# A change to a kernel

A Trainium2 kernel in raw Bass. Each change is traced through the code before it is run; then its result is given, and at the end why.

## The inputs

From the reference program:

~~~python
kernel_name = 'mk_xattn_ffn_d1_seqx_r4_99e47b'
~~~

The reference program's inputs, by name, type and shape:

~~~text
x: float32 [8, 512, 256]
ctx_512: float32 [8, 1024, 128]
L0_xattn_Wk: float32 [256, 256]
L0_xattn_bk: float32 [256]
L0_xattn_Wq: float32 [256, 256]
L0_xattn_bq: float32 [256]
L0_xattn_Wv: float32 [256, 256]
L0_xattn_bv: float32 [256]
L0_xattn_Wck: float32 [128, 256]
L0_xattn_bck: float32 [256]
L0_xattn_Wcq: float32 [256, 256]
L0_xattn_bcq: float32 [256]
L0_xattn_Wcv: float32 [128, 256]
L0_xattn_bcv: float32 [256]
L0_xattn_Wp: float32 [256, 256]
L0_xattn_bp: float32 [256]
L0_ffn_gate_w: float32 [8, 256]
L0_ffn_ln_gamma: float32 [256]
L0_ffn_ln_beta: float32 [256]
L0_ffn_fc1s: float32 [8, 1024, 256]
L0_ffn_b1s: float32 [8, 1024]
L0_ffn_fc2s: float32 [8, 256, 1024]
L0_ffn_b2s: float32 [8, 256]
~~~

## The kernel

This version passes the check below. Parts that the changes do not touch are left out, as marked.

~~~python
import itertools
from collections import namedtuple
from contextlib import ExitStack
import concourse.bass as bass
from concourse import mybir
F32 = mybir.dt.float32
F32R = mybir.dt.float32r
BF16 = mybir.dt.bfloat16
I32 = mybir.dt.int32
U32 = mybir.dt.uint32
ALU = mybir.AluOpType
ACT = mybir.ActivationFunctionType
AX = mybir.AxisListType
P = 128
H, D = 16, 16
UH = 4
# ... lines 17 to 21 left out
SIDES = 2
SIDE = P // SIDES
MAX_ROWS = SIDE - SHIFT_ROWS
# ... lines 25 to 27 left out
LOWEST = -3e38
# ... lines 29 to 35 left out
SCORE_BANKS = 3
RING = 4
BANKS = SCORE_BANKS + RING
# ... lines 39 to 41 left out
PROJ_PIECES = ("proj0", "proj1")
# ... lines 43 to 45 left out
Q_COLS, K_COLS = 1024, 1536
# ... lines 47 to 78 left out
ALONE = PROLOGUE.index(("v", 0))
UNWEIGHTED = 2
WARM_UP = 6
PIECE_EVERY = 5
def piece_beside(a):
    n = ALONE + a // PIECE_EVERY
# ... lines 85 to 90 stand in the diff
def copies(names):
    return sum(is_copied(name) for name in names)
def prologue_piece(n):
    name, half = PROLOGUE[n]
    return Piece(name, half, 0, 0, n, copies([name for name, _ in PROLOGUE[:n + 1]]))
def earlier(b, first, count):
    n = count([name for name, _ in PROLOGUE])
    if not first:
        n = n + count([p[2] for p in pieces(True, False)]) + (b - 1) * count([p[2] for p in pieces(False, False)])
# ... lines 100 to 161 left out
    return turns[k], False
MAX_ORDER = [(kind, SIDES * pair + side, t, chunk)
             for pair in range(UH // SIDES) for t in range(4)
# ... lines 165 to 171 stand in the diff
    NT = T // P
    NC_T = TC // P
    E = w["fc1s"].shape[0]
    assert T == 512 and C == 2 * P and CC == P and NC_T == CROSS_IT and NT == SELF_ITS + 1
    with ExitStack() as stack:
        def sb(name, shape, dt=F32):
            return stack.enter_context(nc.sbuf_tensor(name, shape, dt))
        def ps(name, shape):
            return stack.enter_context(nc.psum_tensor(name, shape, F32))
        def sem(name):
            return stack.enter_context(nc.semaphore(name))
# ... lines 183 to 186 left out
        x_sb = sb("x_sb", [P, NT, C])
# ... lines 188 to 191 left out
        w_q = sb("w_q", [P, KT, C]); w_k = sb("w_k", [P, KT, C]); w_v = sb("w_v", [P, KT, C])
        w_cq = sb("w_cq", [P, KT, C]); w_p = sb("w_p", [P, KT, C])
        w_ck = sb("w_ck", [P, C]); w_cv = sb("w_cv", [P, C])
        bias = sb("bias", [P, 4, 2])
        bias_v = sb("bias_v", [P, 3, KT])
        bias_p = sb("bias_p", [P, C])
        gateT = sb("gateT", [P, KT, E])
        u_sb = sb("u_sb", [P, 2, T])
        y_sb = sb("y_sb", [P, NT, C])
# ... lines 201 to 208 stand in the diff
        mean_var = sb("mean_var", [P, 2, NT, 2])
        rstd = sb("rstd", [P, 2, NT])
        minus_half = sb("minus_half", [P, NT])
        ident = sb("ident", [P, P])
        causal = sb("causal", [P, T])
        masked = sb("masked", [P, 2, T], BF16)
        ones_row = sb("ones_row", [P, T])
# ... lines 216 to 220 left out
        bank_ps = ps("bank_ps", [P, BANKS, T])
        out_ps = ps("out_ps", [P, T])
        weights_in = sem("weights_in"); rest_in = sem("rest_in")
        consts = sem("consts")
        x_in = sem("x_in"); c_in = sem("c_in"); xr_in = sem("xr_in")
        stats_done = [sem("stats0_done"), sem("stats1_done")]
        mv_done = [sem("mv0_done"), sem("mv1_done")]
        rstd_step = [sem("rstd0_step"), sem("rstd1_step")]
        ln_done = [sem("ln0_done"), sem("ln1_done")]
        piece_full = sem("piece_full")
        copied = sem("copied"); proj_added = sem("proj_added")
# ... lines 232 to 248 left out
        y_part = sem("y_part"); y_done = sem("y_done")
        pool_set = sem("pool_set"); q_clear = sem("q_clear"); k_clear = sem("k_clear"); ones_set = sem("ones_set"); ones_in = sem("ones_in")
        xb_done = sem("xb_done")
# ... lines 252 to 258 stand in the diff
            return 2 * len(HALF_PIECES) * piece.of + len(HALF_PIECES) * piece.half + HALF_PIECES.index(piece.name)
        def freed(piece):
            if piece.name == "shift":
# ... lines 262 to 299 left out
        def _(sp):
            def load_tokens(n):
                sp.dma_start(x_sb[:], tokens(x, n)).then_inc(x_in, 16)
            def load_context(n):
                sp.dma_start(ctxT[:], ctx_in[n]).then_inc(c_in, 16)
# ... lines 305 to 330 left out
            def fill(slot, halves, scores=None):
                if scores is not None:
                    sp.wait_ge(scores_ready, scores)
                hf, at = slot // 2, slot % 2 * UH * D
# ... lines 335 to 337 left out
                for r in range(len(Q_PART)):
                    for side in range(SIDES):
                        rows = slice(SIDE * side + D * r, SIDE * side + D * r + D)
# ... lines 341 to 344 left out
            def fill_directly(slot, pair, of_q, landed):
                a, e = (0, Q_COLS) if of_q else (Q_COLS, Q_COLS + K_COLS)
                stack = q_stack if of_q else k_stack
                for r, part in enumerate(Q_PART if of_q else K_PART):
                    for side in range(SIDES):
                        at = D * (UH * slot + SIDES * pair + side)
# ... lines 351 to 353 left out
            def put_shift(slot, number):
# ... lines 355 to 358 left out
                rows = shift_dram[slot % 2].rearrange("t (h s n) -> s t h n", s=SIDES, n=Q_COLS)
# ... lines 360 to 362 left out
            def store_results(n, done):
                sp.wait_ge(expert_scores, done)
                sp.dma_start(tokens(z_rows, n), z_sb[:]).then_inc(z_out, 16)
                sp.wait_ge(base_done, done)
                sp.dma_start(tokens(out, n), x1[:]).then_inc(base_out, 16)
            def stored(batches):
                sp.wait_ge(z_out, 16 * batches)
                sp.wait_ge(base_out, 16 * batches)
            def load_residual(n):
                sp.dma_start(x1[:], tokens(x, n)).then_inc(xr_in, 16)
# ... lines 373 to 409 left out
            sp.wait_ge(*freed(prologue_piece(PROLOGUE.index(("qc", 0)))))
            fill_directly(0, 0, True, first_in[0])
            sp.wait_ge(*freed(prologue_piece(PROLOGUE.index(("kc1", 0)))))
# ... lines 413 to 421 left out
            for side in range(SIDES):
                rows = k_stack[SIDE * side + MAX_ROWS:SIDE * side + SIDE].rearrange("p s h n -> p (s h n)").bitcast(F32)
                sp.dma_start(rows.rearrange("p (c n) -> p c n", n=T),
                             ones_row[0:SHIFT_ROWS].unsqueeze(1).broadcast_to(
                                 [SHIFT_ROWS, UNITS * UH // SIDES * K_COLS // T, T])).then_inc(ones_in, 16)
            put_shift(0, 0)
            sp.wait_ge(*freed(prologue_piece(PROLOGUE.index(("y0T1", 0)))))
# ... lines 429 to 431 left out
            batch(0, True, False, True)
            for b in range(1, MORE):
                batch(b, False, False, True)
# ... lines 435 to 441 stand in the diff
        def self_span(t, at):
            return Span(t, t * P, 0, t * P, at, at + T - t * P)
        def score_spans(i):
# ... lines 445 to 448 left out
            return [self_span(SELF_ITS - 1, 0), self_span(SELF_ITS, T - (SELF_ITS - 1) * P)]
# ... lines 450 to 453 left out
        def _(pe):
            def score_pair(b, g, i, p, first, last):
# ... lines 456 to 458 left out
                for side in (1, 0):
                    turn = ("score", g, i, p, side)
                    bank_free(b, first, last, turn)
                    base, pair = head_place(2 * p + side)
# ... lines 463 to 483 left out
            def max_input(b, g, a, bank):
# ... lines 485 to 497 left out
                base, pair = head_place(h)
                return pe.matmul(bank[:, 0:n], q_stack[base:base + MAX_ROWS, g, pair, qc:qc + P],
                                 k_stack[base:base + MAX_ROWS, g, pair, k0:k0 + n], start=True, stop=True)
            def keep_array_busy(g, n):
                base = SIDE * (n % SIDES)
# ... lines 503 to 512 left out
            def piece(piece, bank):
# ... lines 514 to 538 left out
                elif name in ("y0T0", "y0T1"):
                    pe.wait_ge(ln_done[0], b + 1)
# ... lines 541 to 556 left out
            def bank_free(b, first, last, turn):
# ... lines 558 to 566 left out
                elif user[0] == "score":
                    _, g, i, p, side = user
# ... lines 569 to 571 left out
            def batch(b, first, last):
                for g in range(UNITS):
                    for i in range(ITS):
# ... lines 575 to 586 left out
                        for at in pieces_at(first, last, g, i):
# ... lines 588 to 590 left out
                            elif at[2] == "proj0":
                                pe.wait_ge(*freed(find_piece(b, first, last, "yT1")))
                            elif at[2] == "gate":
                                pe.wait_ge(*freed(find_piece(b, first, last, "zT1")))
# ... lines 595 to 601 left out
            def prologue_maxima(start, stop):
                for s in range(start, stop):
                    if s >= RING:
                        pe.wait_ge(max_done, s - RING + 1)
                    max_input(0, s // N_A, s % N_A, bank_ps[:, SCORE_BANKS + (s + RING_LEAD) % RING])\
                        .then_inc(maxin_ready, 1)
                    n = piece_beside(s)
                    if n is not None:
# ... lines 610 to 618 stand in the diff
                    pe.wait_ge(weights_in, LOADS)
                    pe.wait_ge(*freed(prologue_piece(n - 1)))
                if n >= BANKS:
                    pe.wait_ge(*freed(prologue_piece(n - BANKS)))
# ... lines 623 to 636 left out
            for i in range(ITS - BEHIND, ITS):
                values(B - 1, UNITS - 1, i)
            pe.wait_ge(exp_done, N_EXP * UNITS * B)
            for n, (name, _) in enumerate(EPILOGUE):
                if n >= SCORE_BANKS:
                    pe.wait_ge(*freed(epilogue_piece(B - 1, n - SCORE_BANKS)))
                if name == "proj0":
                    pe.wait_ge(*freed(epilogue_piece(B - 1, EPILOGUE.index(("yT1", 0)))))
# ... lines 645 to 650 stand in the diff
                u = UNITS * b + g
                columns = score_columns(i)
                if u > 0 or i >= PROB_BUFFERS:
# ... lines 654 to 667 left out
            def piece(piece, bank):
# ... lines 669 to 679 left out
                elif name in ("zT0", "zT1", "y0T0", "y0T1"):
                    dst = (y0T if name[0] == "y" else zT)[:, c, :]
                    nc.scalar.copy(dst, bank[:]).then_inc(copied, 1)
# ... lines 683 to 711 left out
            for n in range(len(PROLOGUE)):
                if n == UNWEIGHTED:
                    act.wait_ge(weights_in, LOADS)
                elif n == ALONE:
                    act.wait_ge(v_bias_done, 1)
                    act.wait_ge(consts, 3)
# ... lines 718 to 727 left out
        def _(dve):
            def maximum(b, g, a, bank):
# ... lines 730 to 734 left out
                dst = (chunk_max[:, h * NT + qt, chunk:chunk + 1] if kind == "cross"
                       else row_max[:, g % 2, h, 0, qt:qt + 1])
                dve.wait_ge(maxin_ready, N_A * u + a + 1)
                if kind == "cross":
                    nc.vector.tensor_reduce(dst, bank[:, 0:n], AX.X, ALU.max).then_inc(max_done, 1)
                else:
                    dve.sem_inc(diagonal_seen, 1)
                    nc.vector.tensor_tensor_reduce(masked[:, a % 2, 0:n], bank[:, 0:n], causal[:, T - n:T], 1.0, LOWEST,
                                                   ALU.add, ALU.max, dst).then_inc(max_done, 1)
            def finish_maxima(b, g):
                u = UNITS * b + g
                dve.wait_ge(max_done, N_A * u + N_A)
                nc.vector.tensor_reduce(row_max[:, g % 2, :, 1, :], chunk_max[:].rearrange("p (h t) c -> p h t c", h=UH),
                                        AX.X, ALU.max).then_inc(rowmax_done, 1)
            def tile_stats(which, row, t):
                return nc.vector.bn_stats(stats[:, which, t, :], row)
            def mean_and_var(which, count):
                dve.wait_ge(stats_done[which], count)
                nc.vector.memset(dve_idle[:], 0.0)
                for t in range(NT):
                    ag = nc.vector.bn_aggr(mean_var[:, which, t, :], stats[:, which, t, :])
                ag.then_inc(mv_done[which], 1)
            def norm_stats(which, rows, count):
                for t in range(NT):
# ... lines 759 to 764 stand in the diff
                if name in OUT_PIECES:
                    s = OUT_PIECES.index(name)
                    g = unit % UNITS
# ... lines 768 to 775 left out
                    nc.vector.tensor_tensor(y, sums[:, :, :, 0:D], rden[:, s].unsqueeze(3).broadcast_to([P, NT, UH, D]),
                                            ALU.mult).then_inc(y_part, 1)
                else:
                    c = PROJ_PIECES.index(name)
                    dve.wait_ge(xb_done, b + 1)
                    rows = x1[:, 2 * c:2 * c + 2, :].rearrange("p t c -> p (t c)")
                    nc.vector.tensor_tensor(rows, bank[:], rows, ALU.add).then_inc(proj_added, 1)
            def low_half(piece, bank):
                name, hf = piece.name, piece.half
                dve.wait_ge(high_done, number_of(piece) + 1)
                nc.vector.scalar_tensor_tensor(
                    out=parts_of(piece)[:, 1], in0=bank[:], scalar=bias[:, BIAS[name], hf:hf + 1],
                    in1=parts_of(piece)[:, 0], op0=ALU.add, op1=ALU.subtract).then_inc(low_done, 1)
            def low_shift(piece, bank):
                dve.wait_ge(shift_high, piece.unit + 1)
                nc.vector.scalar_tensor_tensor(
                    out=shift[:, 1, :], in0=bank[0:2 * UH * NT, 0:P], scalar=-1.0, in1=shift[:, 0, :],
                    op0=ALU.mult, op1=ALU.subtract).then_inc(shift_low, 1)
# ... lines 794 to 809 left out
            def batch(b, first, last, more):
                for g in range(UNITS):
                    for i in range(ITS):
# ... lines 813 to 822 left out
                        if (g, i) in TOKEN_STATS and more:
                            t = TOKEN_STATS[g, i]
                            dve.wait_ge(x_in, 16 * b + 48)
                            st = tile_stats(0, x_sb[:, t, :], t)
                            if t == NT - 1:
                                st.then_inc(stats_done[0], 1)
                                mean_and_var(0, b + 3)
                        if (g, i) in RESULT_STATS and not first:
                            t = RESULT_STATS[g, i]
                            dve.wait_ge(proj_added, 2 * b - 1 + t // 2)
                            st = tile_stats(1, x1[:, t, :], t)
                            if t == NT - 1:
                                st.then_inc(stats_done[1], 1)
                                mean_and_var(1, b)
                        if (g, i) == (0, 0) and first:
                            dve.wait_ge(x_in, 32)
                            norm_stats(0, lambda t: x_sb[:, t, :], 2)
            nc.vector.memset(ones_row[:], 1.0).then_inc(ones_set, 1)
# ... lines 841 to 851 stand in the diff
            for n in range(ALONE):
                piece(prologue_piece(n), prologue_bank(n))
            dve.wait_ge(rest_in, REST)
            nc.vector.tensor_tensor(bias_v[:, 2, :], bias_v[:, 0, :], bias_v[:, 1, :], ALU.add).then_inc(v_bias_done, 1)
            for s in range(LEAD):
                maximum(0, s // N_A, s % N_A, bank_ps[:, SCORE_BANKS + (s + RING_LEAD) % RING])
# ... lines 858 to 864 left out
            for b in range(1, MORE):
                batch(b, False, False, True)
            batch(MORE, False, False, False)
# ... lines 868 to 876 stand in the diff
            def hold():
                c = next(idle)
                nc.gpsimd.tensor_tensor(pool_idle[:, c:c + 1], pool_idle[:, 0:1], pool_idle[:, 0:1], ALU.add)
            def deviation(which, count):
                pool.wait_ge(mv_done[which], count)
                hold()
                nc.gpsimd.tensor_scalar(rstd[:, which], mean_var[:, which, :, 1], EPS, None, ALU.add)\
                    .then_inc(rstd_step[which], 1)
                pool.wait_ge(rstd_step[which], 2 * count - 1)
                nc.gpsimd.tensor_tensor(rstd[:, which], rstd[:, which], minus_half[:], ALU.pow)\
                    .then_inc(rstd_step[which], 1)
            def normalize(which, dst, src, count):
                deviation(which, count)
                pool.wait_ge(rstd_step[which], 2 * count)
                hold()
                for t in range(NT):
                    nz = nc.gpsimd.tensor_scalar(dst(t), src(t), mean_var[:, which, t, 0:1], rstd[:, which, t:t + 1],
                                                 ALU.subtract, ALU.mult)
                nz.then_inc(ln_done[which], 1)
            def residual(n):
                pool.wait_ge(xr_in, 16 * n + 16)
                for t in range(NT):
# ... lines 899 to 905 stand in the diff
                g = piece.unit % UNITS
                y = y_sb[:, :, g * UH * D:(g + 1) * UH * D]
                pool.wait_ge(*freed(piece))
                nc.gpsimd.tensor_tensor(y, y, y_add[:].rearrange("p t h d -> p t (h d)"), ALU.add).then_inc(y_done, 1)
            def split_halves(piece):
# ... lines 911 to 916 left out
                nc.gpsimd.tensor_tensor(parts[:, 1, a:e], parts[:, 1, a:e].bitcast(F32), parts[:, 0, a:e].bitcast(F32),
                                        ALU.subtract).then_inc(split_done, 1)
# ... lines 919 to 949 left out
            nc.gpsimd.memset(pool_idle[:], 0.0).then_inc(pool_set, 1)
            pool.wait_ge(pool_set, 1)
            nc.gpsimd.affine_select(out=ident[:], in_=ident[:], compare_op=ALU.not_equal, fill=1.0, base=0,
                                    pattern=[[-1, P]], channel_multiplier=1).then_inc(consts, 1)
            nc.gpsimd.affine_select(out=causal[:, T - P:T], in_=causal[:, T - P:T], compare_op=ALU.is_ge, fill=NEG,
                                    base=0, pattern=[[-1, P]], channel_multiplier=1).then_inc(consts, 1)
            nc.gpsimd.memset(k_stack[:, 0].bitcast(F32), 0.0).then_inc(k_clear, 1)
            deviation(0, 1)
            pool.wait_ge(ln_done[0], 1)
            nc.gpsimd.memset(k_stack[:, 1:4].bitcast(F32), 0.0).then_inc(k_clear, 1)
            nc.gpsimd.memset(v_self[:], 1.0)
            nc.gpsimd.memset(v_cross[:], 1.0).then_inc(consts, 1)
            batch(0, True, False, True)
            for b in range(1, MORE):
                batch(b, False, False, True)
            batch(MORE, False, False, False)
            batch(B - 1, False, True, False)
# ... lines 967 to 976 stand in the diff
    assert C == 2 * P and K == 512
    TESTS = 3
    ROUNDS = 13
    TILE_STEP = 4
    z_flat = z_rows.rearrange("b t c -> (b t) c")
    out_flat = out.rearrange("b t c -> (b t) c")
    with ExitStack() as stack:
        def sb(name, shape, dt=F32):
            return stack.enter_context(nc.sbuf_tensor(name, shape, dt))
        def ps(name, shape):
            return stack.enter_context(nc.psum_tensor(name, shape, F32))
        def sem(name):
            return stack.enter_context(nc.semaphore(name))
# ... lines 990 to 993 left out
        rows = sb("rows", [P, NT, W_ROW])
# ... lines 995 to 999 left out
        stats = sb("ff_stats", [P, NT, 6]); mean_var = sb("ff_mv", [P, NT, 2]); rstd = sb("ff_rstd", [P, NT])
# ... lines 1001 to 1003 left out
        ones = sb("ones", [P, P], BF16); upto = sb("upto", [P, P], BF16)
        iota = sb("iota", [P, P], BF16)
        token = sb("token", [P, 2, TILES], BF16)
        low = sb("low", [P, E]); levels = sb("levels", [P, 1 + TESTS, E]); steps = sb("steps", [P, 1 + TESTS, E])
# ... lines 1008 to 1019 stand in the diff
        index_next = sb("index_next", [P, NT], I32); index = sb("index", [P, NT], I32)
        h_ps = ps("h_ps", [P, 2, K])
        o_ps = ps("o_ps", [P, 2, 512])
# ... lines 1023 to 1028 stand in the diff
        tested = sem("tested"); counted = sem("counted"); round_step = sem("round_step")
        route = sem("route"); route_ps = sem("route_ps")
# ... lines 1031 to 1037 stand in the diff
        o_full = sem("o_full"); o_biased = sem("o_biased"); o_done = sem("o_done")
        added = sem("added")
        block = stack.enter_context(nc.Block())
        @block.sync
        def _(sp):
# ... lines 1043 to 1046 left out
            def load_b2(e):
                sp.dma_start(b2[:], w["b2s"][bass.ds(e, 1), :].broadcast_to([P, C])).then_inc(b2_in, 16)
# ... lines 1049 to 1066 left out
        def _(pe):
# ... lines 1068 to 1075 left out
            def list_products(e, tiles=range(TILES)):
                for t in tiles:
                    pe.wait_ge(onehot_ready, TILES * e + t + 1)
# ... lines 1079 to 1081 left out
            def expert(e, last):
# ... lines 1083 to 1096 left out
                for t in range(NT):
# ... lines 1098 to 1100 left out
                    if t >= 2:
                        pe.wait_ge(o_biased, NT * e + t - 1)
                    for f in range(FT):
# ... lines 1104 to 1127 stand in the diff
                expert(e, e == E - 1)
        @block.scalar
        def _(act):
# ... lines 1131 to 1140 left out
        def _(dve):
            def item_y(e, k):
                dve.wait_ge(item_full, KT * e + k + 1)
                nc.vector.tensor_scalar(yT[:, k, :], transpose_ps[:, k], gamma[:, k:k + 1], beta[:, k:k + 1],
                                        ALU.mult, ALU.add).then_inc(item_free, 1)
            def list_head(e):
# ... lines 1147 to 1176 stand in the diff
                        dve.wait_ge(onehot_used, TILES * e + t - ONEHOTS + 1)
                    nc.vector.tensor_scalar(onehot[:, t % ONEHOTS], iota[:], e_row[:, t:t + 1], None, ALU.is_equal)\
                        .then_inc(onehot_ready, 1)
            def list_tail(e):
                dve.wait_ge(onehot_used, TILES * e + TILES)
                nc.vector.tensor_copy(e_list[:], list_ps[:, 0:2 * NT]).then_inc(list_full, 1)
                dve.wait_ge(list_full, 2 * e + 1)
                if e > 0:
                    dve.wait_ge(expert_set, e)
                nc.vector.scalar_tensor_tensor(out=index_next[:], in0=e_list[:, 0:NT], scalar=float(P),
# ... lines 1187 to 1194 stand in the diff
                nc.vector.memset(dve_idle[:], 0.0)
                for t in range(NT):
                    ag = nc.vector.bn_aggr(mean_var[:, t, :], stats[:, t, :])
                ag.then_inc(mv_done, 1)
            def normalize(e):
                dve.wait_ge(rstd_step, 2 * e + 2)
                for t in range(NT):
                    nz = nc.vector.tensor_scalar(y[:, t, :], rows[:, t, 0:C], mean_var[:, t, 0:1], rstd[:, t:t + 1],
                                                 ALU.subtract, ALU.mult)
                nz.then_inc(y_done, 1)
# ... lines 1205 to 1211 stand in the diff
            def expert(e, last):
                for f in range(FT):
                    if not last:
# ... lines 1215 to 1222 left out
                for t in range(NT):
# ... lines 1224 to 1226 left out
                    nc.vector.tensor_tensor(o[:, t, :], o_ps[:, t % 2, 0:C], b2[:], ALU.add).then_inc(o_biased, 1)
# ... lines 1228 to 1235 left out
            flat = lambda tile: tile[:].rearrange("p e t -> p (e t)")
            wide = lambda tile: tile[:].unsqueeze(2).broadcast_to([P, E, TILES])
# ... lines 1238 to 1243 left out
            init.then_inc(round_step, 1)
            for r in range(ROUNDS):
                dve.wait_ge(round_step, 4 * r + 1)
# ... lines 1247 to 1251 left out
                nc.vector.tensor_reduce(counts[:, 1:, :].rearrange("p n e -> p (n e)"),
                                        reached_ps.rearrange("p (n t) -> p n t", t=TILE_STEP), AX.X, ALU.add)\
                    .then_inc(round_step, 1)
                dve.wait_ge(round_step, 4 * r + 2)
                nc.vector.scalar_tensor_tensor(out=passed[:], in0=counts[:], scalar=K - 0.5, in1=levels[:],
                                               op0=ALU.is_ge, op1=ALU.mult).then_inc(round_step, 1)
                dve.wait_ge(round_step, 4 * r + 3)
# ... lines 1259 to 1300 stand in the diff
            list_head(1)
            norm_stats(0)
            normalize(0)
# ... lines 1304 to 1306 left out
            for e in range(E):
                expert(e, e == E - 1)
        @block.gpsimd
        def _(pool):
            idle = itertools.cycle(range(1, 17))
            def hold():
                c = next(idle)
                nc.gpsimd.tensor_tensor(pool_idle[:, c:c + 1], pool_idle[:, 0:1], pool_idle[:, 0:1], ALU.add)
            def gather(e):
                pool.wait_ge(list_full, 2 * e + 2)
                if e > 0:
                    pool.wait_ge(expert_set, e)
                hold()
                for t in range(NT):
# ... lines 1321 to 1327 stand in the diff
                nc.gpsimd.tensor_scalar(rstd[:], mean_var[:, :, 1], EPS, None, ALU.add).then_inc(rstd_step, 1)
                pool.wait_ge(rstd_step, 2 * e + 1)
                nc.gpsimd.tensor_tensor(rstd[:], rstd[:], minus_half[:], ALU.pow).then_inc(rstd_step, 1)
            def scatter(e):
                for t in range(NT):
                    pool.wait_ge(o_done, NT * e + t + 1)
                    hold()
                    pool.indirect_dma_start(
                        out=out_flat, out_offset=bass.IndirectOffsetOnAxis(ap=index[:, t:t + 1].bitcast(U32), axis=0),
                        in_=o[:, t, :], in_offset=None, compute_op=ALU.add).then_inc(added, 16)
# ... lines 1338 to 1364 stand in the diff
NORM_AT = 0
# ... lines 1366 to 1372 stand in the diff
    from concourse.bass_utils import run_bass_kernel_spmd
    nc = bacc.Bacc("TRN2", target_bir_lowering=False, num_devices=1)
    arrays, ins, w = {}, {}, {}
# ... lines 1376 to 1388 left out
    shape = inputs["x"].shape
    out = nc.dram_tensor("out", shape, F32, kind="ExternalOutput").ap()
# ... lines 1391 to 1393 left out
def program(nc, x, ctx_in, w, out, z_rows=None):
    B, T, C = x.shape
    E = w["fc1s"].shape[0]
    if z_rows is None:
# ... lines 1398 to 1403 stand in the diff
~~~

## The check

Each version is built for the chip and then run in the instruction-level simulator with its race detector on. The run must end, and the outputs must be finite and agree with the reference within bounds. A version can fail by a data race, a semaphore race, a deadlock, NaN or inf, wrong values, a read of memory that it has not written, or a refusal by the build. The simulator fills memory that was never written with NaN and refuses most reads of bytes that still belong to an earlier tile. The race detector takes semaphore waits and drains, with what follows from them, as order. Queue order serves between TensorE's matmuls and transposes, except in the row-tile case below; on another engine it does not order a compute instruction's write after an earlier compute instruction's read, whatever the distance. It also counts as data races, when nothing orders them, two engines on one PSUM bank and 32-partition quadrant, reads included; two matmuls from different row tiles of one tiling mode into one bank and quadrant; and two Pool instructions in which different Q7 cores both read or both write the same 16 partitions, the cores being counted from each operand's start partition. A wait on an engine's compute instruction covers its earlier compute instructions. Most reads of SBUF or PSUM bytes last written under another tensor's name are refused, padding included.

## Change 1, to the kernel above

~~~diff
--- before.py
+++ after.py
@@ -85,6 +85,7 @@
     return n if a >= 0 and a % PIECE_EVERY == 0 and n < len(PROLOGUE) - 1 else None
 EPILOGUE = (("out_cross", 0), ("out_self", 0), ("yT0", 0), ("yT1", 0), ("proj0", 0), ("proj1", 0), ("zT0", 0),
             ("zT1", 0), ("gate", 0))
+MEANWHILE = {"out_self": 1, "yT1": 1, "proj1": 4, "zT1": 1}
 def is_copied(name):
     return not (name in COL or name == "shift" or name in OUT_PIECES or name in PROJ_PIECES)
 Piece = namedtuple("Piece", "name half of unit number copies")
@@ -165,7 +166,7 @@
              for kind, chunk in (("cross", 0), ("cross", 1), ("self", 0)) for side in range(SIDES)]
 def head_place(h):
     return SIDE * (h % SIDES), h // SIDES
-def attention(nc, x, ctx_in, w, z_rows, out, parts_dram, shift_dram, s_all):
+def attention(nc, x, ctx_in, w, z_rows, out, parts_dram, shift_dram, s_all, x1, z_sb, z_out, base_out):
     B, T, C = x.shape
     CC, TC = ctx_in.shape[1:]
     KT = C // P
@@ -201,8 +202,6 @@
         y_add = sb("y_add", [P, NT, UH, D])
         rden = sb("rden", [P, 2, NT, UH])
         yT = sb("yT", [P, KT, T])
-        x1 = sb("x1", [P, NT, C])
-        z_sb = sb("z_sb", [P, NT, C + E])
         zT = sb("zT", [P, KT, T])
         th = sb("th", [P, NT, E])
         stats = sb("stats", [P, 2, NT, 6])
@@ -252,7 +251,6 @@
         v_bias_done = sem("v_bias_done")
         expert_scores = sem("expert_scores")
         base_done = sem("base_done")
-        z_out = sem("z_out"); base_out = sem("base_out")
         MORE = B - 2
         block = stack.enter_context(nc.Block())
         def number_of(piece):
@@ -435,7 +433,6 @@
             batch(MORE, False, False, False)
             batch(B - 1, False, True, False)
             store_results(B - 1, B)
-            stored(B)
         Span = namedtuple("Span", "tile keys queries q0 at end")
         def cross_span(t):
             return Span(t, T + t * P, T, 0, 0, T)
@@ -610,9 +607,11 @@
                         if n >= ALONE + SCORE_BANKS:
                             pe.wait_ge(*freed(prologue_piece(n - SCORE_BANKS)))
                         piece(prologue_piece(n), prologue_bank(n))
+            def multiply_ones(times):
+                for _ in range(times):
+                    pe.matmul(bank_ps[:, BANKS - 1], ones_row[:, 0:P], ones_row[:], start=True, stop=True)
             pe.wait_ge(ones_set, 1)
-            for n in range(WARM_UP):
-                pe.matmul(bank_ps[:, BANKS - 1], ones_row[:, 0:P], ones_row[:], start=True, stop=True)
+            multiply_ones(WARM_UP)
             pe.wait_ge(consts, 1)
             for n in range(ALONE):
                 if n == UNWEIGHTED:
@@ -645,6 +644,8 @@
                 elif name == "gate":
                     pe.wait_ge(*freed(epilogue_piece(B - 1, EPILOGUE.index(("zT1", 0)))))
                 piece(epilogue_piece(B - 1, n), epilogue_bank(n))
+                if name in MEANWHILE:
+                    multiply_ones(MEANWHILE[name])
         @block.scalar
         def _(act):
             def exp_pair(b, g, i, p):
@@ -759,6 +760,12 @@
                     st = tile_stats(which, rows(t), t)
                 st.then_inc(stats_done[which], 1)
                 mean_and_var(which, count)
+            def normalize(which, dst, src, count):
+                dve.wait_ge(rstd_step[which], 2 * count)
+                for t in range(NT):
+                    nz = nc.vector.tensor_scalar(dst(t), src(t), mean_var[:, which, t, 0:1], rstd[:, which, t:t + 1],
+                                                 ALU.subtract, ALU.mult)
+                nz.then_inc(ln_done[which], 1)
             def added(piece, bank):
                 name, b, unit = piece.name, piece.of, piece.unit
                 dve.wait_ge(piece_full, piece.number + 1)
@@ -841,11 +848,7 @@
             nc.vector.memset(q_stack[:, 0].bitcast(F32), 0.0).then_inc(q_clear, 1)
             dve.wait_ge(x_in, 16)
             norm_stats(0, lambda t: x_sb[:, t, :], 1)
-            dve.wait_ge(rstd_step[0], 2)
-            for t in range(NT):
-                nz = nc.vector.tensor_scalar(x_sb[:, t, :], x_sb[:, t, :], mean_var[:, 0, t, 0:1], rstd[:, 0, t:t + 1],
-                                             ALU.subtract, ALU.mult)
-            nz.then_inc(ln_done[0], 1)
+            normalize(0, lambda t: x_sb[:, t, :], lambda t: x_sb[:, t, :], 1)
             nc.vector.memset(q_stack[:, 1:4].bitcast(F32), 0.0).then_inc(q_clear, 1)
             dve.wait_ge(weights_in, LOADS)
             dve.wait_ge(consts, 2)
@@ -868,9 +871,15 @@
             batch(B - 1, False, True, False)
             for n, (name, _) in enumerate(EPILOGUE):
                 piece(epilogue_piece(B - 1, n), epilogue_bank(n))
+                if name in PROJ_PIECES:
+                    c = PROJ_PIECES.index(name)
+                    dve.wait_ge(proj_added, 2 * B - 1 + c)
+                    tile_stats(1, x1[:, 2 * c, :], 2 * c)
+                    st = tile_stats(1, x1[:, 2 * c + 1, :], 2 * c + 1)
                 if name == "proj1":
-                    dve.wait_ge(proj_added, 2 * B)
-                    norm_stats(1, lambda t: x1[:, t, :], B)
+                    st.then_inc(stats_done[1], 1)
+                    mean_and_var(1, B)
+                    normalize(1, lambda t: z_sb[:, t, 0:C], lambda t: x1[:, t, :], B)
         @block.gpsimd
         def _(pool):
             idle = itertools.cycle(range(1, 17))
@@ -899,7 +908,10 @@
                     xb = nc.gpsimd.tensor_tensor(x1[:, t, :], x1[:, t, :], bias_p[:], ALU.add)
                 xb.then_inc(xb_done, 1)
             def second_norm(n):
-                normalize(1, lambda t: z_sb[:, t, 0:C], lambda t: x1[:, t, :], n + 1)
+                if n < B - 1:
+                    normalize(1, lambda t: z_sb[:, t, 0:C], lambda t: x1[:, t, :], n + 1)
+                else:
+                    deviation(1, n + 1)
                 pool.wait_ge(ln_done[1], n + 1)
                 nc.gpsimd.tensor_tensor(x1[:], x1[:], z_sb[:, :, 0:C], ALU.add).then_inc(base_done, 1)
             def add_heads(piece):
@@ -967,10 +979,11 @@
             add_heads(epilogue_piece(B - 1, EPILOGUE.index(("out_self", 0))))
             residual(B - 1)
             second_norm(B - 1)
-def feed_forward(nc, w, z_rows, out, s_all):
+def feed_forward(nc, w, z_rows, out, s_all, z_out, base_out):
     E, C, F = w["fc1s"].shape
     NTOK = z_rows.shape[0] * z_rows.shape[1]
     W_ROW = z_rows.shape[2]
+    BATCHES = z_rows.shape[0]
     K = NTOK // E
     TILES = NTOK // P
     KT, FT, NT = C // P, F // P, K // P
@@ -1008,12 +1021,14 @@
         counts = sb("counts", [P, 1 + TESTS, E]); passed = sb("passed", [P, 1 + TESTS, E])
         reached = sb("reached", [P, TESTS, E, TILES], BF16)
         count = sb("count", [P, E])
+        warm = sb("warm", [P, 512], BF16); minus_ones = sb("minus_ones", [P, P], BF16)
+        chunk_from = sb("chunk_from", [P, NT + 1]); e_at = sb("e_at", [P, NT + 1, TILES]); e_sum = sb("e_sum", [P, TILES])
         above = sb("above", [P, E, TILES], BF16); tied = sb("tied", [P, E, TILES], BF16)
         chosen = sb("chosen", [P, E, TILES], BF16)
         not_first = sb("not_first", [P, E, TILES]); scan = sb("scan", [P, E, TILES])
         place = sb("place", [P, E, TILES]); tmp = sb("tmp", [P, E, TILES])
-        room = sb("room", [P, E]); thr = sb("thr", [P, E])
-        e_place = sb("e_place", [P, TILES]); e_col = sb("e_col", [P, 4, TILES]); e_row = sb("e_row", [P, TILES])
+        room = sb("room", [P, E])
+        e_col = sb("e_col", [P, 4, TILES]); e_row = sb("e_row", [P, TILES])
         onehot = sb("onehot", [P, ONEHOTS, P], BF16)
         e_rhs = sb("e_rhs", [P, TILES, 2, NT], BF16)
         e_list = sb("e_list", [P, 2 * NT])
@@ -1023,6 +1038,7 @@
         transpose_ps = ps("transpose_ps", [P, 2, 512])
         count_ps = ps("count_ps", [P, 2, E * TILES])
         list_ps = ps("list_ps", [P, 512])
+        ahead_ps = o_ps[:, 0, 0:E * TILES]
         reached_ps = h_ps[:, 0, 0:TESTS * E * TILE_STEP]
         w1_in = sem("w1_in"); w2_in = sem("w2_in"); b2_in = sem("b2_in"); small_in = sem("small_in")
         consts = sem("ff_consts"); pool_set = sem("ff_pool_set")
@@ -1031,7 +1047,7 @@
         item_full = sem("item_full"); item_free = sem("item_free")
         list_step = sem("list_step"); onehot_ready = sem("onehot_ready"); onehot_used = sem("onehot_used")
         list_full = sem("list_full")
-        rows_in = sem("rows_in"); stats_done = sem("ff_stats_done"); mv_done = sem("ff_mv_done")
+        rows_in = [sem(f"rows{t}_in") for t in range(NT)]; stats_done = sem("ff_stats_done"); mv_done = sem("ff_mv_done")
         rstd_step = sem("ff_rstd_step"); y_done = sem("ff_y_done")
         expert_set = sem("expert_set")
         h_full = sem("h_full"); h_done = sem("h_done")
@@ -1104,24 +1120,29 @@
                         mm = pe.matmul(o_ps[:, t % 2, 0:C], h[:, f, t * P:(t + 1) * P], w2T[:, f, :],
                                        start=f == 0, stop=f == FT - 1)
                     mm.then_inc(o_full, 1)
-            pe.wait_ge(consts, 3)
+            def multiply_ones(times):
+                for _ in range(times):
+                    pe.matmul(transpose_ps[:, 0], ones[:], warm[:], start=True, stop=True)
+            pe.wait_ge(pool_set, 1)
             for r in range(ROUNDS):
                 pe.wait_ge(tested, r + 1)
                 for t in range(0, TILES, TILE_STEP):
                     mm = pe.matmul(reached_ps, ones[:], reached[:, :, :, t:t + TILE_STEP], start=t == 0,
                                    stop=t == TILES - TILE_STEP)
                 mm.then_inc(counted, 1)
-            pe.wait_ge(route, 2)
+                multiply_ones(ONES_PER_ROUND)
+            pe.wait_ge(consts, 3)
+            pe.wait_ge(route, 1)
             pe.matmul(count_ps[:, 0, :], ones[:], above[:].rearrange("p e t -> p (e t)"), start=True, stop=True)\
                 .then_inc(route_ps, 1)
-            pe.wait_ge(route, 4)
-            for n, tile in enumerate((tied, chosen)):
+            for tile, step in ((tied, 2), (chosen, CHOSEN_STEP)):
                 flat = tile[:].rearrange("p e t -> p (e t)")
-                if n:
-                    pe.wait_ge(route, CHOSEN_STEP)
-                pe.matmul(count_ps[:, 0, :], upto[:], flat, start=True, stop=True)
+                pe.wait_ge(route, step)
                 pe.matmul(count_ps[:, 1, :], ones[:], flat, start=True, stop=True).then_inc(route_ps, 1)
+                pe.matmul(ahead_ps, upto[:], flat, start=True, stop=False)
+                pe.matmul(ahead_ps, minus_ones[:], flat, start=False, stop=True).then_inc(route_ps, 1)
             list_products(0)
+            multiply_ones(ONES_BEFORE_ITEMS)
             for k in range(KT):
                 item_y(0, k)
             for e in range(E):
@@ -1147,30 +1168,23 @@
                 s = LIST_STEPS * e
                 if e > 0:
                     dve.wait_ge(list_full, 2 * e)
-                nc.vector.tensor_copy(e_place[:], place[:, e, :])\
+                at = place[:, e, :]
+                nc.vector.tensor_tensor(e_at[:], at.unsqueeze(1).broadcast_to([P, NT + 1, TILES]),
+                                        chunk_from[:].unsqueeze(2).broadcast_to([P, NT + 1, TILES]), ALU.is_ge)\
                     .then_inc(list_step, 1)
                 dve.wait_ge(list_step, s + 1)
-                for c in range(1, NT):
-                    st = nc.vector.tensor_scalar(e_col[:, c, :], e_place[:], c * P - 0.5, None, ALU.is_ge)
+                nc.vector.tensor_reduce(e_sum[:], e_at[:, 1:NT, :].rearrange("p c t -> p t c"), AX.X, ALU.add)\
+                    .then_inc(list_step, 1)
+                nc.vector.tensor_tensor(e_col[:], e_at[:, 0:NT, :], e_at[:, 1:NT + 1, :], ALU.subtract).then_inc(list_step, 1)
+                dve.wait_ge(list_step, s + 2)
+                nc.vector.scalar_tensor_tensor(out=e_row[:], in0=e_sum[:], scalar=-float(P), in1=at,
+                                               op0=ALU.mult, op1=ALU.add).then_inc(list_step, 1)
+                dve.wait_ge(list_step, s + 3)
+                for v in range(2):
+                    st = nc.vector.tensor_tensor(e_rhs[:, :, v, :], e_col[:].rearrange("p c t -> p t c"),
+                                                 token[:, v, :].unsqueeze(2).broadcast_to([P, TILES, NT]), ALU.mult)
                 st.then_inc(list_step, 1)
-                dve.wait_ge(list_step, s + 2)
-                nc.vector.tensor_scalar(e_col[:, 0, :], e_place[:], -0.5, None, ALU.is_ge)
-                nc.vector.scalar_tensor_tensor(out=e_row[:], in0=e_col[:, 1, :], scalar=-float(P), in1=e_place[:],
-                                               op0=ALU.mult, op1=ALU.add).then_inc(list_step, 1)
-                for c in range(2, NT):
-                    dve.wait_ge(list_step, s + c + 1)
-                    nc.vector.scalar_tensor_tensor(out=e_row[:], in0=e_col[:, c, :], scalar=-float(P), in1=e_row[:],
-                                                   op0=ALU.mult, op1=ALU.add).then_inc(list_step, 1)
-                dve.wait_ge(list_step, s + NT + 1)
-                for c in range(NT - 1):
-                    st = nc.vector.tensor_tensor(e_col[:, c, :], e_col[:, c, :], e_col[:, c + 1, :], ALU.subtract)\
-                        .then_inc(list_step, 1)
-                    dve.wait_ge(list_step, s + NT + 2 + c)
-                for v in range(2):
-                    for c in range(NT):
-                        st = nc.vector.tensor_tensor(e_rhs[:, :, v, c], e_col[:, c, :], token[:, v, :], ALU.mult)
-                st.then_inc(list_step, 1)
-                dve.wait_ge(list_step, s + 2 * NT + 1)
+                dve.wait_ge(list_step, s + LIST_STEPS)
             def onehots(e, tiles=range(TILES)):
                 for t in tiles:
                     if e > 0 or t >= ONEHOTS:
@@ -1187,8 +1201,8 @@
                                                in1=e_list[:, NT:2 * NT], op0=ALU.mult, op1=ALU.add)\
                     .then_inc(list_full, 1)
             def norm_stats(e):
-                dve.wait_ge(rows_in, 16 * NT * (e + 1))
                 for t in range(NT):
+                    dve.wait_ge(rows_in[t], 16 * e + 16)
                     st = nc.vector.bn_stats(stats[:, t, :], rows[:, t, 0:C])
                 st.then_inc(stats_done, 1)
                 dve.wait_ge(stats_done, e + 1)
@@ -1205,7 +1219,8 @@
             def take_over(e):
                 if e > 0:
                     dve.wait_ge(added, 16 * NT * e)
-                dve.wait_ge(rows_in, 16 * NT * (e + 1))
+                for t in range(NT):
+                    dve.wait_ge(rows_in[t], 16 * e + 16)
                 nc.vector.tensor_copy(index[:], index_next[:])
                 nc.vector.tensor_copy(weight[:], rows[:, :, C + e])\
                     .then_inc(expert_set, 1)
@@ -1259,42 +1274,34 @@
                 nc.vector.tensor_reduce(low[:], passed[:].rearrange("p n e -> p e n"), AX.X, ALU.max)\
                     .then_inc(round_step, 1)
                 dve.wait_ge(round_step, 4 * r + 4)
-                nc.vector.tensor_tensor(levels[:], low[:].unsqueeze(1).broadcast_to([P, 1 + TESTS, E]), steps[:],
-                                        ALU.add).then_inc(round_step, 1)
-            nc.vector.tensor_copy(thr[:], low[:]).then_inc(route, 1)
-            dve.wait_ge(route, 1)
-            nc.vector.tensor_tensor(above[:], s_all[:], wide(thr), ALU.is_gt).then_inc(route, 1)
-            nc.vector.tensor_tensor(tied[:], s_all[:], wide(thr), ALU.is_equal).then_inc(route, 1)
+                if r < ROUNDS - 1:
+                    nc.vector.tensor_tensor(levels[:], low[:].unsqueeze(1).broadcast_to([P, 1 + TESTS, E]), steps[:],
+                                            ALU.add).then_inc(round_step, 1)
+            nc.vector.tensor_tensor(above[:], s_all[:], wide(low), ALU.is_gt).then_inc(route, 1)
+            nc.vector.tensor_tensor(tied[:], s_all[:], wide(low), ALU.is_equal).then_inc(route, 1)
             dve.wait_ge(route_ps, 1)
             nc.vector.tensor_reduce(count[:], count_ps[:, 0, :].rearrange("p (e t) -> p e t", e=E), AX.X, ALU.add)\
                 .then_inc(route, 1)
-            dve.wait_ge(route, 4)
+            dve.wait_ge(route, 3)
             nc.vector.tensor_scalar(room[:], count[:], -1.0, float(K), ALU.mult, ALU.add).then_inc(route, 1)
-            nc.vector.memset(not_first[:], 1.0).then_inc(route, 1)
-            dve.wait_ge(route, 6)
-            nc.vector.memset(not_first[:, :, 0:1], 0.0).then_inc(route, 1)
-            dve.wait_ge(route, 7)
+            dve.wait_ge(consts, 3)
             def ranks(step, n):
                 dve.wait_ge(route_ps, n)
                 nc.vector.tensor_tensor_scan(flat(scan), flat(not_first), count_ps[:, 1, :], 0.0, ALU.mult, ALU.add)\
                     .then_inc(route, 1)
                 dve.wait_ge(route, step + 1)
-                nc.vector.tensor_tensor(flat(tmp), flat(scan), count_ps[:, 1, :], ALU.subtract).then_inc(route, 1)
+                dve.wait_ge(route_ps, n + 1)
+                nc.vector.tensor_tensor(flat(place), flat(scan), ahead_ps, ALU.add).then_inc(route, 1)
                 dve.wait_ge(route, step + 2)
-                nc.vector.tensor_tensor(flat(place), flat(tmp), count_ps[:, 0, :], ALU.add).then_inc(route, 1)
-                dve.wait_ge(route, step + 3)
-            ranks(7, 2)
+            ranks(4, 2)
             nc.vector.tensor_tensor(tmp[:], place[:], wide(room), ALU.is_le).then_inc(route, 1)
-            dve.wait_ge(route, 11)
+            dve.wait_ge(route, 7)
             nc.vector.tensor_tensor(tmp[:], tmp[:], tied[:], ALU.mult).then_inc(route, 1)
+            dve.wait_ge(route, 8)
+            nc.vector.tensor_tensor(chosen[:], tmp[:], above[:], ALU.add).then_inc(route, 1)
+            ranks(CHOSEN_STEP, 4)
+            nc.vector.tensor_tensor(place[:], place[:], chosen[:], ALU.mult).then_inc(route, 1)
             dve.wait_ge(route, 12)
-            nc.vector.tensor_tensor(chosen[:], tmp[:], above[:], ALU.add).then_inc(route, 1)
-            ranks(CHOSEN_STEP, 3)
-            nc.vector.tensor_tensor(tmp[:], place[:], chosen[:], ALU.mult).then_inc(route, 1)
-            dve.wait_ge(route, 17)
-            nc.vector.tensor_scalar(place[:], tmp[:], -1.0, None, ALU.add).then_inc(route, 1)
-            dve.wait_ge(route, 18)
-            dve.wait_ge(consts, 3)
             list_head(0)
             onehots(0)
             list_tail(0)
@@ -1321,7 +1328,7 @@
                     pool.indirect_dma_start(
                         out=rows[:, t, :], out_offset=None, in_=z_flat,
                         in_offset=bass.IndirectOffsetOnAxis(ap=index_next[:, t:t + 1].bitcast(U32), axis=0))\
-                        .then_inc(rows_in, 16)
+                        .then_inc(rows_in[t], 16)
             def reciprocal_deviation(e):
                 pool.wait_ge(mv_done, e + 1)
                 hold()
@@ -1338,27 +1345,38 @@
             nc.gpsimd.memset(ident[:], 0.0)
             nc.gpsimd.memset(ones[:], 1.0)
             nc.gpsimd.memset(upto[:], 1.0)
+            nc.gpsimd.memset(warm[:], 1.0)
             nc.gpsimd.memset(minus_half[:], -0.5)
             nc.gpsimd.memset(pool_idle[:], 0.0).then_inc(pool_set, 1)
             pool.wait_ge(pool_set, 1)
+            nc.gpsimd.memset(minus_ones[:], -1.0)
+            for c in range(NT):
+                nc.gpsimd.memset(chunk_from[:, c:c + 1], c * P + 0.5)
+            nc.gpsimd.memset(chunk_from[:, NT:NT + 1], -LOWEST)
+            nc.gpsimd.memset(not_first[:, :, 1:TILES], 1.0)
+            nc.gpsimd.memset(not_first[:, :, 0:1], 0.0)
             nc.gpsimd.affine_select(out=ident[:], in_=ident[:], compare_op=ALU.not_equal, fill=1.0, base=0,
                                     pattern=[[-1, P]], channel_multiplier=1).then_inc(consts, 1)
             nc.gpsimd.affine_select(out=upto[:], in_=upto[:], compare_op=ALU.is_ge, fill=0.0, base=0,
                                     pattern=[[1, P]], channel_multiplier=-1).then_inc(consts, 1)
-            nc.gpsimd.iota(iota[:], pattern=[[1, P]], base=0, channel_multiplier=0, allow_small_or_imprecise_dtypes=True)
+            nc.gpsimd.iota(iota[:], pattern=[[1, P]], base=1, channel_multiplier=0, allow_small_or_imprecise_dtypes=True)
             nc.gpsimd.iota(token[:, 0, :], pattern=[[1, TILES]], base=0, channel_multiplier=0,
                            allow_small_or_imprecise_dtypes=True)
             nc.gpsimd.iota(token[:, 1, :], pattern=[[0, TILES]], base=0, channel_multiplier=1,
                            allow_small_or_imprecise_dtypes=True).then_inc(consts, 1)
+            pool.wait_ge(z_out, 16 * BATCHES)
             gather(0)
             reciprocal_deviation(0)
+            pool.wait_ge(base_out, 16 * BATCHES)
             for e in range(E - 1):
                 gather(e + 1)
                 reciprocal_deviation(e + 1)
                 scatter(e)
             scatter(E - 1)
             pool.wait_ge(added, 16 * NT * E)
-CHOSEN_STEP = 13
+CHOSEN_STEP = 9
+ONES_PER_ROUND = 4
+ONES_BEFORE_ITEMS = 32
 ONEHOTS = 12
 LIST_ITEMS = 6
 TAKE_OVER_AT = 4
@@ -1366,7 +1384,7 @@
 def list_tiles(f, tiles=32):
     each = -(-tiles // LIST_ITEMS)
     return range(min(f * each, tiles), min((f + 1) * each, tiles))
-LIST_STEPS = 2 * 4 + 1
+LIST_STEPS = 5
 def kernel(**inputs):
     import numpy as np
     import concourse.bacc as bacc
@@ -1398,6 +1416,11 @@
         z_rows = nc.dram_tensor("z_rows", (B, T, C + E), F32).ap()
     parts_dram = nc.dram_tensor("parts_dram", (2, 2, P, Q_COLS + K_COLS), F32).ap()
     shift_dram = nc.dram_tensor("shift_dram", (2, SHIFT_ROWS, UH * Q_COLS), F32).ap()
-    with nc.sbuf_tensor("s_all", [P, E, B * T // P], F32) as s_all:
-        attention(nc, x, ctx_in, w, z_rows, out, parts_dram, shift_dram, s_all)
-        feed_forward(nc, w, z_rows, out, s_all)
+    with ExitStack() as stack:
+        s_all = stack.enter_context(nc.sbuf_tensor("s_all", [P, E, B * T // P], F32))
+        x1 = stack.enter_context(nc.sbuf_tensor("x1", [P, T // P, C], F32))
+        z_sb = stack.enter_context(nc.sbuf_tensor("z_sb", [P, T // P, C + E], F32))
+        z_out = stack.enter_context(nc.semaphore("z_out"))
+        base_out = stack.enter_context(nc.semaphore("base_out"))
+        attention(nc, x, ctx_in, w, z_rows, out, parts_dram, shift_dram, s_all, x1, z_sb, z_out, base_out)
+        feed_forward(nc, w, z_rows, out, s_all, z_out, base_out)
~~~

### Trace

1. The hunks, in order.
 - `MEANWHILE` is added. `attention` takes `x1`, `z_sb`, `z_out` and `base_out` from outside, and their inner declarations go.
 - SP loses the closing `stored(B)`.
 - PE gains `multiply_ones` into `bank_ps[:, BANKS - 1]` (bank index 6), used in the warm-up and after four epilogue pieces.
 - DVE gains `normalize`. In the epilogue it takes stats per proj piece and normalizes the last batch into `z_sb`; Pool then runs only `deviation` there.
 - `feed_forward`: new SBUF tensors `warm`, `minus_ones`, `chunk_from`, `e_at`, `e_sum`. `ahead_ps` aliases `o_ps[:, 0]`. `rows_in` becomes a list of semaphores.
 - PE routing: new waits on `route`, and a new order of matmuls into `count_ps` and `ahead_ps`.
 - DVE `list_head` is rewritten to 5 steps; `norm_stats` and `take_over` wait per tile.
 - DVE routing is renumbered; `place` becomes 1-based and `not_first` moves to Pool.
 - Pool: new constants, `iota` base 1, waits on `z_out` and `base_out`. `CHOSEN_STEP` is 9 and `LIST_STEPS` is 5. `program` allocates the hoisted objects.

2. Sizes. `list_tiles` has `tiles=32` and K = 512 = NTOK/E, so TILES = 4E = 32 and E = 8, NTOK = 4096, NT = 4. T = 512 makes B = 8. The hoisted `x1` takes 4096 B per partition and `z_sb` 4·264·4 = 4224 B. They now also stand during `feed_forward`, whose total cannot be formed because declarations are left out.

3. Removed `stored(B)`: can `gather(0)` read `z_rows` before the last store lands? `pool.wait_ge(z_out, 16 * BATCHES)` stands directly before `gather(0)`: 8 stores of 16 give 128. `scatter` adds into `out` only after `pool.wait_ge(base_out, 16 * BATCHES)`. `x1` and `z_sb` outlive both blocks, so their bytes are not reused under the DMAs.

4. Epilogue `multiply_ones` into bank 6: is an earlier reader of that bank still active? PE first passes `pe.wait_ge(exp_done, N_EXP * UNITS * B)`, and the exponentials follow the maxima of the last unit through the shift. The bank's other users in the last batch are in left-out lines. `ones_row` is written by the DVE memset and was waited for by `ones_set`.

5. DVE's last normalize: may `z_sb` still be in use from batch 6? In `added`, DVE waits `xb_done` 8. Pool's `residual(7)` waits `xr_in`, and its load writes `x1`; `store_results` sent `z_sb` only after `expert_scores`. The wait that places that load behind `stored` lies in left-out lines. Program order on Pool also puts its read of `z_sb` in `second_norm(6)` before `residual(7)`, so `xb_done` covers it.

6. The stats counts. At proj0 the wait is `proj_added` 2·8−1 = 15, at proj1 it is 16. Tiles 0 and 1 are taken first, then 2 and 3, and the last `st` raises `stats_done[1]` to 8. `mv_done[1]` becomes 8, Pool's `deviation(1, 8)` raises `rstd_step[1]` to 16, and DVE waits 2·8 = 16. DVE's increment makes `ln_done[1]` 8, after Pool's seven, and Pool waits for 8. The two incrementing engines are ordered through `xb_done`.

7. `feed_forward` constants. PE waits `pool_set` 1 before reading `ones` and `warm`; both memsets precede the `pool_idle` memset on Pool, so the increment covers them. `upto` and `minus_ones` are read after `pe.wait_ge(consts, 3)`. DVE reads `not_first` and `chunk_from` after its own `consts` 3. All of these are written first.

8. `list_head` by hand: `e_at` makes step 1, `e_sum` 2, `e_col` 3, `e_row` 4, `e_rhs` 5, equal to `LIST_STEPS`. For rank 129: `e_at` = 1,1,0,0,0, `e_sum` 1, `e_row` 1, and `e_col` has its one in chunk 1; `iota` starts at 1 and matches. Rank 512 gives sum 3 and row 128. A token not chosen has place 0, row 0 and no match. For expert 1 the wait `list_full` 2 precedes the overwrite of `e_row`. The values are right.

9. `place` = `scan` + `ahead_ps`: inclusive total over tiles plus (inclusive prefix minus tile total), the 1-based rank. The matmul with `stop=False` opens the group in `o_ps` bank 0 and `minus_ones` closes it.

10. `route` on DVE, by hand: `above` 1, `tied` 2, `count` 3, `room` 4, first `ranks` 5 and 6, the two `tmp` writes 7 and 8, `chosen` 9, second `ranks` 10 and 11, masked `place` 12. The DVE waits 3, 5, 6, 7, 8, 10, 11, 12 match. `route_ps`: `above` 1, `tied` 2 and 3, `chosen` 4 and 5; `ranks(4, 2)` and `ranks(CHOSEN_STEP, 4)` wait for 2, 3 and 4, 5. No wait is unreachable.

11. Which PSUM bank does each access use? `count_ps` is `[P, 2, E * TILES]` fp32: 2·256·4 = 2048 B, a single bank. `h_ps`, `o_ps` and `transpose_ps` take two banks each and `list_ps` one, so these five fill the 8 banks and `count_ps` cannot be spread over two. `count_ps[:, 0]` and `count_ps[:, 1]` are therefore halves of one bank.

12. Is the read of half 0 finished before PE writes half 1? PE after the `above` product (`route_ps` 1) passes `pe.wait_ge(route, step)` with step 2 for `tied`, then runs `pe.matmul(count_ps[:, 1, :], ones[:], flat, ...)`. DVE issues `above` (1), `tied` (2), waits `route_ps` 1, then reads `count_ps[:, 0, :]` in the `tensor_reduce` into `count`, which only on completion makes `route` 3.

13. So a value of 2 says nothing about that reduce. The removed line was `pe.wait_ge(route, 4)`; in the old numbering `thr` 1, `above` 2, `tied` 3, `count` 4, so it did hold PE behind the reduce. With the new numbering the equal point is 3. Both accesses are released after `route_ps` 1 and `route` 2, with no path from the reduce to the matmul. The Trainium skill's PSUM page states that a TensorE write and a VectorE read in one bank and quadrant collide even at disjoint columns.

14. Other places. The `chosen` matmul waits `route` 9, after both `ranks` reads (5 and 6), so that pass is ordered. `multiply_ones` writes `transpose_ps[:, 0]` before the items are transposed on the same PE queue. Tile 0's `rows_in[0]` gets 16 per expert, and the waits ask for `16 * e + 16`.

15. Weighing. The algebra and the semaphore counts hold, and steps 3 and 6 close on printed lines. The missing order in step 12 is met once on every run, in the routing phase, independent of input values. The forecast is a data race: the PE write to `count_ps[:, 1]` against the DVE read of `count_ps[:, 0]` in one PSUM bank.

Verdict before the run: it fails with a data race (chance of passing: 4 in 100).

### Result

The version failed with a data race.

~~~text
PsumBankConflict: PSUM bank conflict (core 0): PE WRITE(count_ps) and the earlier DVE READ(count_ps) both use PSUM bank 6, partitions 0-31, and nothing orders them: the earlier instruction is DVE instruction #2527 and engine PE is only synchronized with DVE instructions through #2526.
Prior Instruction I-22165 : DVE TensorReduce wait:S[route_ps]>=1 out=[dt.float32@count_set:[[8, 128], [1, 8]]] in=[dt.float32@count_ps_set:[[512, 128], [32, 8], [1, 32]]] op=AluOpType.add axis=AxisListType.X  update:S[route]++1
Current Instruction I-20752 :  PE Matmult wait:S[route]>=2 out=[dt.float32@count_ps_set+256:[[512, 128], [1, 256]]] in=[dt.bfloat16@tied_set:[[256, 128], [1, 256]], dt.bfloat16@ones_set:[[128, 128], [1, 128]]] start_tensor_calc=True stop_tensor_calc=True tile_size=(128, 128) tile_position=(0, 0)  update:S[route_ps]++1
~~~

## Trying a fix

Step 12 found it: PE's matmul into `count_ps[:, 1, :]` waits `route` 2 while the DVE TensorReduce, #2527, reads `count_ps[:, 0, :]` in bank 6. DVE's synchronized #2526 stops short of it. Step 13 gives the equal point, `route` 3, which a repair must restore.

~~~diff
--- before.py
+++ after.py
@@ -1136,5 +1136,5 @@
             pe.matmul(count_ps[:, 0, :], ones[:], above[:].rearrange("p e t -> p (e t)"), start=True, stop=True)\
                 .then_inc(route_ps, 1)
-            for tile, step in ((tied, 2), (chosen, CHOSEN_STEP)):
+            for tile, step in ((tied, 3), (chosen, CHOSEN_STEP)):
                 flat = tile[:].rearrange("p e t -> p (e t)")
                 pe.wait_ge(route, step)
~~~

With `route` 3 the reduce has completed before PE writes the other half of the bank. The reduce needs only `route_ps` 1, which PE's earlier `above` product gives, so no cycle arises and no count changes. The `chosen` pass stands behind `route` 9, after both `ranks` reads. No space is added. A later fault that this one hid, in the lists or the gathers, is the remaining risk, and the printed lines show none. Chance of passing: 88 in 100.

The patched version passed the check.

The run confirms that `route` 3 orders PE's `tied` product behind the count reduce, without a deadlock; the patched version was not run on a chip. The patch cures the fault. It gives up the overlap of that reduce with the `tied` product, and keeps the rest of the change. The product could instead go to the second bank of `h_ps`, likely idle there, if the scan in `ranks` read it from that bank; this was not run. No run tested a hunk alone.

## Why change 1 failed

The check and the Trainium skill's PSUM page decide it: a TensorE write and a VectorE read in one bank and quadrant at the same time raise `PSUM_COLLISION`, and the reader can get wrong data. Before the change `pe.wait_ge(route, 4)` kept the accesses apart. After it PE waited only for `route` 2, which the reduce does not raise. A chip is open to harm whenever the two overlap; no run on a chip tested whether they do.

The trace in hindsight. The forecast was right. Step 12 decided it, with step 11 for the bank and step 13 for the old value against the new equal point. The recounts hold: `route` 1 to 12, `route_ps` 1 to 5, 2048 B for `count_ps`, five list steps, `rstd_step[1]` 16.

Step 2 left the SBUF total open; the build went through, which settles space for this version. Steps 4 and 5 rest in part on left-out lines: the last users of bank 6 in attention, and the wait before the reload of `x1`. The failing message names no conflict there, and the patched version keeps those lines and passes.

To carry over. When semaphore steps are renumbered, find which instruction each wait used to stand behind and count its new value. Where that wait guards PSUM, count every access by another engine to the same bank and quadrant too, reads and writes, whatever columns it touches.
